# A change to a kernel

A Trainium2 kernel in raw Bass. Each change is traced through the code before it is run; then its result is given, and at the end why.

## The inputs

From the reference program:

~~~python
kernel_name = 'mk_perceiver_d1_seqx_r2_7e8c6c'
~~~

The reference program's inputs, by name, type and shape:

~~~text
x: float32 [4, 128, 1024]
ctx_2048: float32 [4, 2048, 1024]
L0_xattn_Wq: float32 [1024, 1024]
L0_xattn_bq: float32 [1024]
L0_xattn_Wkv: float32 [1024, 2048]
L0_xattn_bkv: float32 [2048]
L0_xattn_Wp: float32 [1024, 1024]
L0_xattn_bp: float32 [1024]
L0_attn_Wq: float32 [1024, 1024]
L0_attn_bq: float32 [1024]
L0_attn_Wk: float32 [1024, 1024]
L0_attn_bk: float32 [1024]
L0_attn_Wv: float32 [1024, 1024]
L0_attn_bv: float32 [1024]
L0_attn_Wo: float32 [1024, 1024]
L0_attn_bo: float32 [1024]
L0_ffn_gate_up_packed: int32 [5632, 128]
L0_ffn_gate_up_scales: float16 [8, 5632]
L0_ffn_down_packed: int32 [1024, 352]
L0_ffn_down_scales: float16 [22, 1024]
~~~

## The kernel

This version passes the check below. Parts that the changes do not touch are left out, as marked.

~~~python
from contextlib import ExitStack
import numpy as np
import concourse.bass as bass
from concourse import mybir
ALU = mybir.AluOpType
ACT = mybir.ActivationFunctionType
AX = mybir.AxisListType
F32 = mybir.dt.float32
F16 = mybir.dt.float16
U16 = mybir.dt.uint16
I32 = mybir.dt.int32
P = 128
B, S, D = 4, 128, 1024
T = B * S // P
HEADS, HD = 16, 64
KD = D // P
HALF = 512
NKV = 4 * 2048
KVT = NKV // P
# ... lines 20 to 30 left out
NCH_UP, NCH = H_TILES // 2, H_TILES // 2 + 2 * NB
# ... lines 32 to 41 left out
class Chip:
    def __init__(self, nc):
        self.nc = nc
        self.all = ExitStack()
        self.rows_loaded, self.loads = self.sem("rows_loaded"), 0
        self.turn_sems, self.turns = [self.sem(f"turn_{n}") for n in ("turned", "hi", "lo")], 0
        self.row_added, self.rows_added = self.sem("row_added"), 0
        self.norm_sems, self.norms = [self.sem(f"norm_{n}") for n in ("steps", "var", "root", "rows")], 0
    def sem(self, name):
        return self.all.enter_context(self.nc.semaphore(name))
    def sb(self, ctx, name, shape, dt):
        return ctx.enter_context(self.nc.sbuf_tensor(name, shape, dt))
    def ps(self, ctx, name, shape, dt):
        return ctx.enter_context(self.nc.psum_tensor(name, shape, dt))
def start(chip, ident_d, ident32, ident16, x_d, x, x_loaded):
    nc = chip.nc
    loaded, made = chip.sem("ident_loaded"), chip.sem("ident_made")
# ... lines 59 to 96 left out
class Turner:
    STEPS = 3 * T + 5
    def __init__(self, chip, ctx, banks, src, block_of, xt_hi, xt_lo, ident32, normed=None, stats=None,
                 loaded=None):
        self.nc, self.banks, self.src, self.block_of = chip.nc, banks, src, block_of
        self.xt_hi, self.xt_lo, self.ident32, self.normed, self.loaded = xt_hi, xt_lo, ident32, normed, loaded
        self.turned, self.hi_ready, self.lo_ready = chip.turn_sems
        self.step, self.var_ready, self.root_ready, self.rows_ready = chip.norm_sems
        self.units = [(t, h) for t in range(T) for h in range(2)]
        self.first, self.norms = chip.turns * len(self.units), chip.norms
# ... lines 107 to 114 left out
    def tensor(self, pe):
        for n, (t, h) in enumerate(self.units):
            if self.normed is not None and h == 0:
                pe.wait_ge(self.rows_ready, self.norms * T + t + 1)
            if n >= len(self.banks):
                pe.wait_ge(self.lo_ready, self.first + n - len(self.banks) + 1)
            for k in range(4):
                last = self.nc.tensor.transpose(self.bank(n)[:, k * P:(k + 1) * P],
                                                self.block_of(self.src, t, 4 * h + k), self.ident32[:])
            last.then_inc(self.turned, 1)
    def wait_tile(self, pe, t):
        pe.wait_ge(self.lo_ready, self.first + 2 * t + 2)
    def part(self, t, h):
# ... lines 128 to 137 stand in the diff
                                      scale=X_SCALE).then_inc(self.hi_ready, 1)
    def vector(self, dve):
        nc = self.nc
        if self.normed is not None:
            at = self.norms * self.STEPS
            var, root, tmp, rstd = (self.small[:, k, :] for k in range(4))
            if self.loaded is not None:
                dve.wait_ge(self.loaded, 16)
# ... lines 146 to 148 left out
            dve.wait_ge(self.step, at + 2 * T)
            for t in range(T):
                nc.vector.bn_aggr(self.aggr[:, t, :], self.stats[:, t, :, :]).then_inc(self.step, 1)
            dve.wait_ge(self.step, at + 3 * T)
            nc.vector.tensor_scalar(var, self.aggr[:, :, 1], LN_EPS, None, ALU.add).then_inc(self.var_ready, 1)
            dve.wait_ge(self.var_ready, self.norms + 1)
            rsqrt_steps(nc, dve, self.step, at + 3 * T, self.root_ready, self.norms + 1, var, root, tmp, rstd)
            for t in range(T):
                nc.vector.tensor_scalar(self.src[:, t, :], self.normed[:, t, :], self.aggr[:, t, 0:1],
                                        rstd[:, t:t + 1], ALU.subtract, ALU.mult).then_inc(self.rows_ready, 1)
# ... lines 159 to 164 left out
class WeightPanels:
    def __init__(self, chip, ctx, tag, sources, to=None, stage=None):
        self.nc, self.sources = chip.nc, sources
        self.loaded = [chip.sem(f"{tag}_loaded{j}") for j in range(2)]
        self.hi_ready, self.lo_ready = chip.sem(f"{tag}_hi"), chip.sem(f"{tag}_lo")
        self.summed, self.taken = chip.sem(f"{tag}_summed"), chip.sem(f"{tag}_taken")
# ... lines 171 to 177 left out
    def load(self, sp, n):
        assert n == self.next_load
        self.next_load += 1
        if n >= 2:
            sp.wait_ge(self.lo_ready, n - 1)
        sp.dma_start(self.stage[n % 2], self.sources[n])\
            .then_inc(self.loaded[n % 2], 16)
    def high(self, act, n):
        act.wait_ge(self.loaded[n % 2], 16 * (n // 2 + 1))
        if n >= 2 and self.in_ring[n]:
            act.wait_ge(self.summed, T * (n - 1))
        self.nc.scalar.activation(self.parts[n][0], self.stage[n % 2], ACT.Copy, scale=W_SCALE)\
            .then_inc(self.hi_ready, 1)
    def low(self, dve, n):
        dve.wait_ge(self.hi_ready, n + 1)
# ... lines 193 to 199 stand in the diff
    with ExitStack() as ctx:
        acc = [chip.ps(ctx, f"{tag}_acc{n}", [P, HALF], F32) for n in range(2 * T)]
        turner = Turner(chip, ctx, acc[T:], *rows)
        block = ctx.enter_context(nc.Block())
        kw, tokens = ahead or (None, None)
        @block.sync
# ... lines 206 to 231 stand in the diff
            for n in range(count):
                for t in range(T):
                    dve.wait_ge(panels.summed, T * (first + n) + t + 1)
                    nc.vector.scalar_tensor_tensor(out=out(n, t), in0=acc[T * (n % 2) + t][:], scalar=UNSCALE,
                                                   in1=addend(n, t), op0=ALU.mult,
                                                   op1=ALU.add).then_inc(panels.taken, 1)
                    if stats is not None and n == count - 1 and t > 0:
                        dve.wait_ge(panels.taken, T * (first + n) + t)
                        row_stats(nc, chip.norm_sems[0], *stats, t - 1)
# ... lines 241 to 250 stand in the diff
                row_stats(nc, chip.norm_sems[0], *stats, T - 1)
        @block.tensor
        def _(pe):
            turner.tensor(pe)
            for n in range(count):
                w_hi, w_lo = panels.parts[first + n]
                pe.wait_ge(panels.lo_ready, first + n + 1)
                for t in range(T):
                    if n == 0:
                        turner.wait_tile(pe, t)
# ... lines 261 to 267 left out
                    last.then_inc(panels.summed, 1)
        @block.gpsimd
        def _(pool):
            if added is not None:
                rows_, row = added
                pool.wait_ge(chip.rows_loaded, 16 * chip.loads)
                nc.gpsimd.tensor_tensor(rows_[:], rows_[:], row.unsqueeze(1).to_broadcast((P, T, D)),
# ... lines 275 to 282 stand in the diff
def per_head(ap):
    return ap.unsqueeze(2).to_broadcast((P, HEADS, HD))
class Queries:
    DONE = 2
    def __init__(self, chip, ctx, q, exp_scale, twice):
        self.nc, self.q, self.exp_scale, self.twice = chip.nc, q, exp_scale, twice
        self.amax, self.scale, self.inv = (chip.sb(ctx, f"qq_{n}", [P, T, HEADS], F32) for n in ("amax", "scale", "inv"))
        self.scaled, self.step = chip.sem("qq_scaled"), chip.sem("qq_steps")
    def vector(self, dve):
        nc = self.nc
        nc.vector.tensor_scalar(self.q[:], self.q[:], HD ** -0.5, None, ALU.mult).then_inc(self.scaled, 1)
# ... lines 294 to 303 left out
    def round(self, dve):
        nc = self.nc
        q = self.q[:].rearrange("p t (h d) -> p (t h) d", d=HD)
        dve.wait_ge(self.scaled, 5)
        nc.vector.tensor_tensor(q, q, self.inv[:].rearrange("p t h -> p (t h)").unsqueeze(2)
# ... lines 309 to 363 stand in the diff
        self.rows = [chip.sb(ctx, f"kv_rows{s}", [P, KD, P], F32) for s in range(2)]
        self.hi = [chip.sb(ctx, f"kv_xthi{s}", [P, KD, P], F16) for s in range(2)]
        self.lo = [chip.sb(ctx, f"kv_xtlo{s}", [P, KD, P], F16) for s in range(2)]
        self.loaded = [chip.sem(f"kv_rows_loaded{s}") for s in range(2)]
        self.hi_ready, self.lo_ready = chip.sem("kv_xt_hi"), chip.sem("kv_xt_lo")
    def high(self, act, i, s):
        act.wait_ge(self.loaded[s], 16 * (i + 1))
        self.nc.scalar.activation(self.hi[s][:], self.rows[s][:], ACT.Copy, scale=X_SCALE).then_inc(self.hi_ready, 1)
    def low(self, dve, i, s):
# ... lines 373 to 379 stand in the diff
    vmax_cleared = chip.sem("kv_vmax_cleared")
# ... lines 381 to 387 stand in the diff
        s_room = q_t[:].rearrange("p h n -> p (h n)")
        s_rows = s_room[:, 0:8 * HALF].bitcast(F32).rearrange("p (s k n) -> p s k n", s=4, n=P)
        s_hi = s_room[:, 8 * HALF:12 * HALF].rearrange("p (s k n) -> p s k n", s=4, n=P)
        s_lo = s_room[:, 12 * HALF:16 * HALF].rearrange("p (s k n) -> p s k n", s=4, n=P)
# ... lines 392 to 399 left out
        step, int_ready, keys_begun = chip.sem("kv_steps"), chip.sem("kv_int_ready"), chip.sem("kv_keys_begun")
# ... lines 401 to 406 left out
        LAST_PAIR = KVT // 2 - 1
# ... lines 408 to 411 left out
        S2, S1, S3, S4 = range(4)
        def each_pair(eng, body):
            body(0, True, False)
            with eng.Fori(1, LAST_PAIR) as i:
                body(i, False, False)
            body(LAST_PAIR, False, True)
        @block.sync
        def _(sp):
# ... lines 420 to 430 left out
            def store_values(i):
                sp.wait_ge(v_taken, 4 * i + 4)
                dst = v_d[:, :, bass.ds(2 * i, 2), :].rearrange("h p a d -> p h a d")
                sp.dma_start(dst, val[:]).then_inc(v_stored, 16)
            def body(i, first, last, reused=True):
                if not first:
                    store_values(i - 1)
                if not last:
                    sp.wait_ge(s_summed, 4 * i + 4)
                    for s in range(2):
                        sp.wait_ge(src.lo_ready, 2 * i + s + 1)
                        sp.dma_start(rows[s][:], ctx_d[bass.ds(2 * i + 2 + s, 1)].rearrange("a p k n -> (a p) k n"))\
                            .then_inc(src.loaded[s], 16)
                if not first:
                    if reused:
                        sp.wait_ge(k_stored, 16 * i - 16)
                        sp.sem_inc(keys_begun, 1)
                    turn_keys(i - 1, 1, 1)
                    turn_keys(i - 1, 0, 2)
# ... lines 450 to 462 stand in the diff
            turn_keys(LAST_PAIR, 1, 1)
            heads.own_keys(sp, 2 * LAST_PAIR + 1, parts[1][:, 0].rearrange("p c d -> p (c d)"))
            heads.rest(sp, 2 * LAST_PAIR)
            turn_keys(LAST_PAIR, 0, 2)
            heads.own_keys(sp, 2 * LAST_PAIR, parts[0][:, 0].rearrange("p c d -> p (c d)"))
            store_values(LAST_PAIR)
            store_keys(LAST_PAIR)
        @block.tensor
        def _(pe):
            def turn_queries(n):
                t, g = n // 2, n % 2
                if n < 4:
                    pe.wait_ge(k_taken, 7 * LAST_PAIR + C12)
                else:
                    pe.wait_ge(q_t_ready, n - 3)
                for h in range(8):
                    last = nc.tensor.transpose(q_bank[n][:, h, :] if n < 4 else q_bank[n - 4][:, h, :],
                                               queries.twice[:, t, 8 * g + h, :, :].rearrange("p c d -> p (c d)"),
                                               ident16[:])
                last.then_inc(q_turned, 1)
            def value_sums(i, first, s, c):
                if not first:
                    pe.wait_ge(v_taken, 4 * (i - 1) + 2 * s + c + 1)
                for k in range(KD):
                    for q, (a, b) in enumerate(((xt_hi, w_hi), (xt_hi, w_lo), (xt_lo, w_hi))):
                        last = nc.tensor.matmul(v_acc[2 * s + c][:], a[s][:, k, :], b[:, c, k, :],
                                                start=(k == 0 and q == 0), stop=(k == KD - 1 and q == 2))
                last.then_inc(v_summed, 1)
            def product(bank, x_hi, x_lo, w):
                b_hi, b_lo = kw.parts[w]
                for k in range(KH):
                    for q, (a, b) in enumerate(((x_hi, b_hi), (x_hi, b_lo), (x_lo, b_hi))):
                        last = nc.tensor.matmul(k_acc[bank][:], a[:, k, :], b[:, k, :],
                                                start=(k == 0 and q == 0), stop=(k == KH - 1 and q == 2))
                last.then_inc(k_summed, 1)
            def low_half(s):
                return xt_hi[s][:, 0:KH, :], xt_lo[s][:, 0:KH, :]
            def high_half(s):
                return xt_hi[s][:, KH:KD, :], xt_lo[s][:, KH:KD, :]
            def summed_rows(n):
                return s_hi[:, n], s_lo[:, n]
            def body(i, first, last):
# ... lines 505 to 532 stand in the diff
                product(3, *high_half(1), 6)
                pe.wait_ge(m1_ready, i + 1)
# ... lines 535 to 551 stand in the diff
            def queries_out(n):
                t, g = n // 2, n % 2
                act.wait_ge(q_turned, n + 1)
                nc.scalar.activation(q_t[:, 8 * g:8 * g + 8, t * P:(t + 1) * P], q_bank[n % 4], ACT.Copy)\
                    .then_inc(q_t_ready, 1)
            def sums_high(i, n, parted):
# ... lines 558 to 560 left out
                nc.scalar.activation(s_hi[:, n], s_rows[:, n], ACT.Copy, scale=X_SCALE).then_inc(s_hi_ready, 1)
            def key_high(i, first, s, n):
# ... lines 563 to 565 left out
                nc.scalar.activation(parts[s][:, :, 0, :], heads_of(key[:, s, :]), ACT.Copy).then_inc(khi_ready, 1)
            def value_abs(i, s):
                act.wait_ge(v_taken, 4 * i + 2 * s + 2)
                act.wait_ge(v_ready, 2 * i + s)
                nc.scalar.activation(heads_of(vabs), val[:, :, s, :], ACT.Abs).then_inc(abs_ready, 1)
            def body(i, first, last):
                if not first:
                    act.wait_ge(v_summed, 4 * i)
                    src.high(act, i, 1)
# ... lines 575 to 583 stand in the diff
                    sums_high(i + 1, S3, 7 * i + M7)
                    sums_high(i + 1, S4, 7 * i + M3)
                key_high(i, first, 1, 1)
# ... lines 587 to 593 left out
                if first:
                    act.wait_ge(v_taken, 2)
                    nc.scalar.activation(heads_of(vabs), val[:, :, 0, :], ACT.Abs).then_inc(abs_ready, 1)
# ... lines 597 to 601 left out
                key_high(i, first, 0, 2)
                if last:
                    value_abs(i, 1)
# ... lines 605 to 616 stand in the diff
                dve.wait_ge(s_hi_ready, 4 * i + n + 1)
                nc.vector.scalar_tensor_tensor(out=s_lo[:, n], in0=s_rows[:, n], scalar=X_SCALE, in1=s_hi[:, n],
                                               op0=ALU.mult, op1=ALU.subtract).then_inc(s_lo_ready, 1)
            def take_key(i, product, bank, other, out):
                dve.wait_ge(k_summed, 7 * i + product)
                nc.vector.scalar_tensor_tensor(out=out, in0=k_acc[bank][:], scalar=UNSCALE, in1=other,
                                               op0=ALU.mult, op1=ALU.add).then_inc(k_taken, 1)
            def quantise(i, s, m):
# ... lines 625 to 627 left out
                nc.vector.tensor_reduce(amax[:], rows_, AX.X, ALU.max, apply_absolute_value=True).then_inc(step, 1)
                dve.wait_ge(step, n + 1)
                nc.vector.tensor_scalar(scale[:], amax[:], 1.0 / LEVELS, 1e-8, ALU.mult, ALU.max).then_inc(step, 1)
                dve.wait_ge(step, n + 2)
                nc.vector.reciprocal(inv[:], scale[:]).then_inc(step, 1)
                nc.vector.tensor_scalar(scale64[:], scale[:], K_SCALE, None, ALU.mult).then_inc(step, 1)
                dve.wait_ge(step, n + 4)
                nc.vector.tensor_tensor(rows_, rows_, per_head(inv[:]), ALU.mult).then_inc(step, 1)
                dve.wait_ge(step, n + 5)
                nc.vector.tensor_scalar(key[:, s, :], key[:, s, :], MAGIC, MAGIC, ALU.add, ALU.subtract)\
                    .then_inc(step, 1)
                dve.wait_ge(step, n + 6)
                nc.vector.tensor_tensor(rows_, rows_, per_head(scale64[:]), ALU.mult).then_inc(int_ready, 1)
            def low_parts(i, s, m):
                dve.wait_ge(khi_ready, 2 * i + m)
                nc.vector.tensor_tensor(parts[s][:, :, 1, :], heads_of(key[:, s, :]), parts[s][:, :, 0, :],
                                        ALU.subtract).then_inc(parts_ready, 1)
            def take_value(i, s, c):
                dve.wait_ge(v_summed, 4 * i + 2 * s + c + 1)
                cols = slice(D + c * HALF, D + (c + 1) * HALF)
                h = c * (HALF // HD)
                nc.vector.scalar_tensor_tensor(
                    out=val[:, h:h + HALF // HD, s, :], in0=v_acc[2 * s + c][:].rearrange("p (h d) -> p h d", d=HD),
                    scalar=UNSCALE, in1=bias[:, cols].rearrange("p (h d) -> p h d", d=HD),
                    op0=ALU.mult, op1=ALU.add).then_inc(v_taken, 1)
# ... lines 653 to 657 left out
            def body(i, first, last):
                if not first:
                    src.low(dve, i, 1)
                    value_max(i - 1, 1, False)
                dve.wait_ge(m1_ready, i + 1)
                take_key(i, M6, 1, key[:, 0, left], key[:, 0, right])
                if first:
# ... lines 665 to 671 stand in the diff
                dve.wait_ge(k_taken, 7 * i + U2)
                take_key(i, M7, 1, key[:, 0, right], key[:, 1, left])
                dve.wait_ge(k_taken, 7 * i + U3)
                take_key(i, M5, 2, key[:, 1, left], key[:, 1, right])
                take_key(i, M5, 2, key[:, 0, right], key[:, 0, right])
                take_key(i, M4, 3, key[:, 1, left], key[:, 1, left])
                if not last:
                    sums_low(i + 1, S2)
                    sums_low(i + 1, S1)
                    sums_low(i + 1, S3)
                take_key(i, M2, 0, key[:, 0, left], key[:, 0, left])
                quantise(i, 1, 1)
                dve.wait_ge(k_taken, 7 * i + U4)
# ... lines 685 to 692 stand in the diff
                quantise(i, 0, 2)
                take_value(i, 1, 0)
                value_max(i, 0, first)
                low_parts(i, 0, 2)
                take_value(i, 1, 1)
                if last:
# ... lines 699 to 712 stand in the diff
            def sums(i, reused):
                for s in range(2):
                    pool.wait_ge(src.loaded[s], 16 * (i + 1))
                if reused:
                    pool.wait_ge(s_lo_ready, 4 * i)
                a11, a12 = rows[0][:, 0:KH, :], rows[0][:, KH:KD, :]
# ... lines 719 to 721 left out
                nc.gpsimd.tensor_tensor(s_rows[:, S2], s_rows[:, S1], a11, ALU.subtract).then_inc(s_summed, 1)
                nc.gpsimd.tensor_tensor(s_rows[:, S3], a11, a21, ALU.subtract).then_inc(s_summed, 1)
                pool.wait_ge(s_summed, 4 * i + 3)
                nc.gpsimd.tensor_tensor(s_rows[:, S4], a12, s_rows[:, S2], ALU.subtract).then_inc(s_summed, 1)
            def body(i, first, last):
                if not last:
                    sums(i + 1, True)
                pool.wait_ge(k_taken, 7 * i + C21)
                nc.gpsimd.tensor_tensor(key[:, 1, :], key[:, 1, :], bias[:, 0:D], ALU.add).then_inc(key_biased, 1)
                pool.wait_ge(k_taken, 7 * i + C12)
                nc.gpsimd.tensor_tensor(key[:, 0, :], key[:, 0, :], bias[:, 0:D], ALU.add)\
                    .then_inc(key_biased, 1)
            sums(0, False)
            each_pair(pool, body)
    return [(sem, 16 * (LAST_PAIR + 1)) for sem in (k_stored, v_stored)]
class HeadLoads:
    def __init__(self, chip, kt_d, v_d, room):
        self.kt_d, self.v_d = kt_d, v_d
        self.kt, self.v_raw = [room], None
        self.kt_loaded, self.v_loaded = [chip.sem(f"at_kt_loaded{j}") for j in range(2)], chip.sem("at_v_loaded")
# ... lines 742 to 759 left out
def attend_quantised(chip, q_t, exp_scale, heads, v_scale, col, twice, o, ident32, ident16, x_d, x, stores):
    nc = chip.nc
    SLOTS = 2 * T
    SC = 1024
    CH = NKV // SC
# ... lines 765 to 767 left out
    AHEAD = 2
# ... lines 769 to 779 left out
    turned, out_v, out_s = chip.sem("at_turned"), chip.sem("at_out_vector"), chip.sem("at_out_scalar")
    summed, dma_summed = chip.sem("at_summed"), chip.sem("at_dma_summed")
# ... lines 782 to 784 left out
    with ExitStack() as ctx:
# ... lines 786 to 795 left out
        bias = [chip.sb(ctx, f"at_bias{j}", [P, 1], F32) for j in range(2)]
# ... lines 797 to 813 left out
        def each_pair(eng, body):
            body(0, True, False)
            with eng.Fori(1, PAIRS - 1) as i:
                body(i, False, False)
            body(PAIRS - 1, False, True)
        @block.sync
        def _(sp):
# ... lines 821 to 826 left out
            def body(i, first, last):
# ... lines 828 to 855 left out
        def _(pool):
# ... lines 857 to 884 left out
            def body(i, first, last):
                for j in range(2):
                    move_out(i, j)
                    if not last:
                        fetch(2 * i + 2 + j, j)
# ... lines 890 to 892 left out
        def _(pe):
# ... lines 894 to 898 left out
            def scores(h, n, pos):
# ... lines 900 to 902 left out
                for b in range(SC // HALF):
                    cols = slice(c * SC + b * HALF, c * SC + (b + 1) * HALF)
# ... lines 905 to 920 left out
            def sums(g, n, k):
                if k == 3:
                    pe.wait_ge(out_v, g + 1)
                else:
                    pe.wait_ge(out_s, OUT0 + 3 * g + k + 1)
                for b in range(GB):
                    last = nc.tensor.matmul(outp[n // T][:, n % T, :], probt[k][:, b, :], v_int[n // T][:, EC // P + k * GB + b, :],
                                            start=False, stop=(k == 3 and b == GB - 1))
                last.then_inc(summed, 1)
# ... lines 930 to 967 left out
            def body(i, first, last):
                for n in range(SLOTS):
                    for c in range(CH):
                        ahead, pos = (n + 1, c + AHEAD) if c + AHEAD < CH else (n + 2, c + AHEAD - CH)
                        if not (last and ahead >= SLOTS):
                            if pos == 0:
                                inputs_ready(i, ahead)
                            scores(i * SLOTS + ahead, ahead, pos)
                        if not (first and n == 0):
                            finish_slot(i, n, c)
# ... lines 978 to 1105 left out
            def body(i, first, last):
                for n in range(SLOTS):
                    g = i * SLOTS + n
                    exps(i, g, n, 0)
                    if not (first and n == 0):
                        for k in range(3):
                            turned_out(g - 1, k)
                    exps(i, g, n, 1)
# ... lines 1114 to 1120 left out
        rows = heads_of(y[:, t, :])
# ... lines 1122 to 1129 left out
        rows = heads_of(y[:, t, :])
# ... lines 1131 to 1134 left out
        rows = heads_of(y[:, t, :])
# ... lines 1136 to 1140 left out
    turned, q_out, k_out = chip.sem("ca_turned"), chip.sem("ca_q_out"), chip.sem("ca_k_out")
    scored, masked, maxed = chip.sem("ca_scored"), chip.sem("ca_masked"), chip.sem("ca_maxed")
    exps_done, p_turned, p_out = chip.sem("ca_exp"), chip.sem("ca_p_turned"), chip.sem("ca_p_out")
    summed, inv_ready, o_ready = chip.sem("ca_summed"), chip.sem("ca_inv"), chip.sem("ca_o")
# ... lines 1145 to 1215 left out
            def sums(g):
                t, c = groups[g]
                pe.wait_ge(p_out, g + 1)
                if g >= 2:
                    pe.wait_ge(o_ready, g - 1)
                for j in range(HG):
                    h = head_of(c, j)
                    last = nc.tensor.matmul(outp[g % 2][:, j, 0:HD], p_t[g % 2][:, j, :], y_v[:, t, h * HD:(h + 1) * HD],
                                            start=True, stop=True)
                last.then_inc(summed, 1)
# ... lines 1226 to 1290 left out
    def __init__(self, chip, words, scale, words_d, scales_d):
        self.words, self.scale, self.words_d, self.scales_d = words, scale, words_d, scales_d
        self.words_loaded = [chip.sem(f"ff_words_loaded{n}") for n in range(len(self.LOADS))]
        self.raw_loaded, self.row_loaded = chip.sem("ff_raw_loaded"), chip.sem("ff_row_loaded")
# ... lines 1295 to 1298 left out
    def load(self, sp, n):
        lo, hi = self.LOADS[n]
        sp.dma_start(self.words[:, (lo // 4) % 2, lo % 4:lo % 4 + hi - lo, :], self.words_d[:, lo:hi, :])\
            .then_inc(self.words_loaded[n], 16)
# ... lines 1303 to 1309 left out
    def __init__(self, chip, tag, scale, mag, sign, coarse, fine, hi, lo):
        self.nc, self.scale, self.mag, self.sign = chip.nc, scale, mag, sign
        self.coarse, self.fine, self.hi, self.lo = coarse, fine, hi, lo
        self.step, self.ready = chip.sem(f"{tag}_steps"), chip.sem(f"{tag}_ready")
    def scales_of(self, c):
        half, b = divmod(c - NCH_UP, NB)
        first = c if c < NCH_UP else NCH_UP + half * (NB - 1 + SLOTS_LAST) + b
# ... lines 1317 to 1323 left out
        first, slots = self.scales_of(c)
# ... lines 1325 to 1357 left out
def project_and_feed_forward(chip, panels, first, feed, room, o, x, row, ident32, out_d):
    nc = chip.nc
    QC = 2
    COLS = QC * P
# ... lines 1362 to 1366 left out
    UP_SUMMED = QC * NCH_UP
    y = o
    units = [(t, h) for t in range(T) for h in range(2)]
    with ExitStack() as ctx:
# ... lines 1371 to 1377 left out
        xt_hi = chip.sb(ctx, "f_xthi", [P, KD, T * P], F16)
        xt_lo = chip.sb(ctx, "f_xtlo", [P, KD, T * P], F16)
# ... lines 1380 to 1392 left out
        o_turned, o_hi_ready, o_lo_ready = (chip.sem(f"wo_{n}") for n in ("turned", "hi", "lo"))
        wo_summed, wo_taken, row_added = chip.sem("wo_summed"), chip.sem("wo_taken"), chip.sem("wo_row_added")
        stat_step, aggr_step, var_ready = chip.sem("ln_stats"), chip.sem("ln_aggr"), chip.sem("ln_var")
        ln_root_ready, ln_step, rows_ready = chip.sem("ln_root"), chip.sem("ln_steps"), chip.sem("ln_rows")
        x_turned, x_hi_ready, x_lo_ready = (chip.sem(f"ff_x_{n}") for n in ("turned", "hi", "lo"))
        scaled = chip.sem("ff_scaled")
        summed, sig_ready, hid_step = chip.sem("ff_summed"), chip.sem("ff_sig"), chip.sem("ff_hid_steps")
# ... lines 1400 to 1418 left out
        def _(pe):
# ... lines 1420 to 1426 left out
            def products(t, n):
# ... lines 1428 to 1430 left out
                w_hi, w_lo = panels.parts[first + n]
# ... lines 1432 to 1461 left out
            for c in range(NCH_UP):
                weights.wait(pe, c)
                w_hi, w_lo = weights.hi[c % 2], weights.lo[c % 2]
                for j in range(QC):
                    if c:
                        pe.wait_ge(hid_ready, QC * (c - 1) + j + 1)
                    for g in range(2):
                        cols = slice(g * COLS + j * P, g * COLS + (j + 1) * P)
# ... lines 1470 to 1474 left out
            for m, (half, b) in enumerate(down):
                weights.wait(pe, NCH_UP + m)
                w_hi, w_lo = weights.hi[(NCH_UP + m) % 2], weights.lo[(NCH_UP + m) % 2]
# ... lines 1478 to 1489 left out
        def _(dve):
            def make(c):
# ... lines 1492 to 1495 left out
                if c == 0:
                    count = None
                elif c == 1:
                    freed, count = wo_summed, 2 * T
                elif c - 2 < NCH_UP:
                    count = QC * (c - 1)
                else:
                    count = UP_SUMMED + T * (c - 1 - NCH_UP)
# ... lines 1504 to 1517 left out
            def finish(t):
                dve.wait_ge(squared, t + 1)
                total, var, root, tmp, rstd = (small[:, k, t:t + 1] for k in range(5))
# ... lines 1521 to 1530 left out
            def take_x(t, n):
                cols = slice(n * HALF, (n + 1) * HALF)
# ... lines 1533 to 1535 left out
            def normalise(t):
# ... lines 1537 to 1541 left out
                var, root, tmp, rstd = (ln_small[:, k, t:t + 1] for k in range(4))
# ... lines 1543 to 1583 left out
        def _(act):
# ... lines 1585 to 1595 left out
            def root(t):
                act.wait_ge(var_ready, t + 1)
                nc.scalar.activation(ln_small[:, 1, t:t + 1], ln_small[:, 0, t:t + 1], ACT.Sqrt).then_inc(ln_root_ready, 1)
# ... lines 1599 to 1632 left out
def natural(src, t, k):
# ... lines 1634 to 1636 left out
def build(nc, a, out_d):
    chip = Chip(nc)
    kt_d = nc.dram_tensor("keys_turned", (HEADS, P, NKV), F16, kind="Internal").ap()
    v_d = nc.dram_tensor("values", (HEADS, P, KVT, HD), F32, kind="Internal").ap()
# ... lines 1641 to 1643 left out
    def cols(n):
        return slice(n * HALF, (n + 1) * HALF)
    with chip.all, ExitStack() as whole:
        ident32 = chip.sb(whole, "ident32", [P, P], F32)
        ident16 = chip.sb(whole, "ident16", [P, P], F16)
        o = chip.sb(whole, "o", [P, T, D], F32)
        x = chip.sb(whole, "x", [P, T, D], F32)
        x_loaded = chip.sem("x_loaded")
        start(chip, a["ident"], ident32, ident16, x_d, x, x_loaded)
        with ExitStack() as cross:
            q_t = chip.sb(cross, "q_t", [P, HEADS, T * P], F16)
            exp_scale = chip.sb(cross, "exp_scale", [P, HEADS, T], F32)
            v_scale = chip.sb(cross, "v_scale", [P, 2, D], F32)
            twice = chip.sb(cross, "q_twice", [P, T, HEADS, 2, HD], F16)
            vmax = v_scale[:, 1, :]
            col = chip.sb(cross, "vs_col", [P, 2, KD], F32)
            heads = HeadLoads(chip, kt_d, v_d, x[:].rearrange("p t n -> p (t n)").bitcast(F16))
            with ExitStack() as c:
                w_hi = chip.sb(c, "kv_whi", [P, 2, KD, HALF], F16)
                w_lo = chip.sb(c, "kv_wlo", [P, 2, KD, HALF], F16)
                wk = chip.sb(c, "kv_wk", [P, 7, 2, KD // 2, HALF], F16)
                kv_bias = chip.sb(c, "kv_bias", [P, 2 * D], F32)
# ... lines 1666 to 1673 stand in the diff
                         .rearrange("p (k n) -> p k n", n=HALF) for j in range(2)]
# ... lines 1675 to 1690 stand in the diff
            bias = chip.sb(c, "bias", [P, 4, D], F32)
            tables = chip.sb(c, "rope_tables", [P, 2, HD], F32)
            mask = chip.sb(c, "mask", [P, P], F32)
            panels = WeightPanels(chip, c, "wt", [h for w in ("wp", "wq2", "wk2", "wv2", "wo") for h in halves(a[w])])
            WORDS_AT = 8 * D + NSC * HALF // 2
            space = chip.sb(c, "space", [P, WORDS_AT + 4 * D], F32)
# ... lines 1697 to 1701 left out
            xt_hi, xt_lo = both[:, 0], both[:, 1]
            y_v, y_q, y_k = rows_at(0), rows_at(9 * D), rows_at(13 * D)
            q_t = space[:, 4 * D:8 * D].rearrange("p (k n) -> p k n", n=T * P)
            room = {"mag": part_at(0, (2 * D, "p (k n) -> p k n"), I32, n=HALF),
# ... lines 1706 to 1747 left out
    last = INNER - LAST * P + (tiles - (NB - 1) * WORD) // 2 * (2 * P) + 2 * lanes + tiles % 2
# ... lines 1749 to 1790 left out
~~~

## The check

Each version is built for the chip and then run in the instruction-level simulator with its race detector on. The run must end, and the outputs must be finite and agree with the reference within bounds. A version can fail by a data race, a semaphore race, a deadlock, NaN or inf, wrong values, a read of memory that it has not written, or a refusal by the build. The simulator fills memory that was never written with NaN and refuses most reads of bytes that still belong to an earlier tile.

## Change 1, to the kernel above

~~~diff
--- before.py
+++ after.py
@@ -128,10 +128,11 @@
         return slice(None), slice(4 * h, 4 * h + 4), slice(t * P, (t + 1) * P)
     def blocks(self, n):
         return self.bank(n)[:].rearrange("p (k n) -> p k n", n=P)
-    def scalar(self, act):
+    def root(self, act):
         if self.normed is not None:
             act.wait_ge(self.var_ready, self.norms + 1)
             self.nc.scalar.activation(self.small[:, 1, :], self.small[:, 0, :], ACT.Sqrt).then_inc(self.root_ready, 1)
+    def scalar(self, act):
         for n, (t, h) in enumerate(self.units):
             act.wait_ge(self.turned, self.first + n + 1)
             self.nc.scalar.activation(self.xt_hi[self.part(t, h)], self.blocks(n), ACT.Copy,
@@ -193,7 +194,7 @@
         self.nc.vector.scalar_tensor_tensor(out=self.parts[n][1], in0=self.stage[n % 2], scalar=W_SCALE,
                                             in1=self.parts[n][0], op0=ALU.mult,
                                             op1=ALU.subtract).then_inc(self.lo_ready, 1)
-def project(chip, tag, panels, first, count, split_first, split_after, rows, addend, out, added=None, beside=None,
+def project(chip, tag, panels, first, count, split_first, split_after, rows, addend, out, added=None, beside=None, high_first=0,
             stats=None, ahead=None):
     nc = chip.nc
     splits = list(split_first) + [m for n in range(count) for m in split_after[n]]
@@ -206,26 +207,41 @@
         def _(sp):
             last = splits[-1] if splits else panels.next_load - 3
             if ahead is not None:
-                kw.load(sp, turner.rows_ready, T * (turner.norms + 1))
+                kw.load(sp, turner.turned, turner.first + len(turner.units))
             while panels.next_load < min(len(panels.sources), last + 3):
                 panels.load(sp, panels.next_load)
         @block.scalar
         def _(act):
+            turner.root(act)
+            for m in splits[:high_first]:
+                panels.high(act, m)
             turner.scalar(act)
-            for m in splits:
+            for m in splits[high_first:]:
                 panels.high(act, m)
                 if ahead is not None and m == 1:
                     for s in range(2):
                         tokens.high(act, 0, s)
             if ahead is not None:
-                act.wait_ge(panels.lo_ready, len(panels.sources))
-                for m in range(4):
-                    kw.high(act, m)
+                act.wait_ge(panels.lo_ready, 3)
+                kw.high(act, 0)
+                kw.high(act, 1)
+                act.wait_ge(panels.lo_ready, 4)
+                kw.high(act, 2)
+                kw.high(act, 3)
         @block.vector
         def _(dve):
             turner.vector(dve)
             for m in split_first:
+                if ahead is not None and m == 2:
+                    kw.sums(dve, 0)
                 panels.low(dve, m)
+            if ahead is not None:
+                kw.low(dve, 0)
+                kw.sums(dve, 1)
+                kw.low(dve, 1)
+                kw.sums(dve, 2)
+                for s in range(2):
+                    tokens.low(dve, 0, s)
             dve.wait_ge(chip.rows_loaded, 16 * chip.loads)
             if added is not None:
                 dve.wait_ge(chip.row_added, chip.rows_added + 1)
@@ -241,10 +257,7 @@
                 for m in split_after[n]:
                     panels.low(dve, m)
                 if ahead is not None and n == 0:
-                    for m in range(3):
-                        kw.low(dve, m)
-                    for s in range(2):
-                        tokens.low(dve, 0, s)
+                    kw.low(dve, 2)
                     kw.low(dve, 3)
             dve.wait_ge(panels.taken, T * (first + count))
             if stats is not None:
@@ -275,8 +288,6 @@
                                         ALU.add).then_inc(chip.row_added, 1)
             if beside is not None:
                 beside(pool)
-            if ahead is not None:
-                kw.sums(pool)
     chip.rows_added += added is not None
 def heads_of(ap):
     return ap.rearrange("p (h d) -> p h d", d=HD)
@@ -309,55 +320,54 @@
                                 .to_broadcast((P, T * HEADS, HD)), ALU.mult).then_inc(self.scaled, 1)
         dve.wait_ge(self.scaled, 6)
         nc.vector.tensor_scalar(self.q[:], self.q[:], MAGIC, MAGIC, ALU.add, ALU.subtract).then_inc(self.scaled, 1)
-    def scalar(self, act):
+    def scalar(self, act, c):
         act.wait_ge(self.scaled, 7)
-        for c in range(2):
-            self.nc.scalar.activation(self.twice[:, :, :, c, :], self.q[:].rearrange("p t (h d) -> p t h d", d=HD),
-                                      ACT.Copy).then_inc(self.step, 1)
+        self.nc.scalar.activation(self.twice[:, :, :, c, :], self.q[:].rearrange("p t (h d) -> p t h d", d=HD),
+                                  ACT.Copy).then_inc(self.step, 1)
 class KeyWeights:
-    def __init__(self, chip, wk, x, key, wkv):
-        self.nc, self.wkv = chip.nc, wkv
+    def __init__(self, chip, wk, whole, key, val, wkv):
+        self.nc, self.wkv, self.whole = chip.nc, wkv, whole
         self.loaded, self.summed = chip.sem("kw_loaded"), chip.sem("kw_summed")
         self.hi_ready, self.lo_ready = chip.sem("kw_hi"), chip.sem("kw_lo")
-        whole = x[:].rearrange("p t n -> p (t n)").rearrange("p (k n) -> p k n", n=HALF)
-        self.whole = whole
         b11, b21 = whole[:, 0:KD // 2, :], whole[:, KD // 2:KD, :]
         b12 = wk[:, 6].rearrange("p q k n -> p (q k n)").bitcast(F32).rearrange("p (k n) -> p k n", n=HALF)
         b22 = key[:].rearrange("p s n -> p (s n)").rearrange("p (k n) -> p k n", n=HALF)
-        self.b11, self.b21, self.b12, self.b22 = b11, b21, b12, b22
-        self.raw = (b11, b21, b22, b11, b12, b22, b21)
+        t1 = val[:].rearrange("p h s d -> p (h s d)").rearrange("p (k n) -> p k n", n=HALF)
+        self.b11, self.b21, self.b12, self.b22, self.t1 = b11, b21, b12, b22, t1
+        self.raw = (b22, b21, b11, t1, b22, b12, b21)
         self.parts = [(wk[:, n, 0], wk[:, n, 1]) for n in range(7)]
-    def load(self, sp, rows_ready, n):
+    def load(self, sp, turned, n):
         sp.dma_start(self.b12, self.wkv[1][:, 0:KD // 2, :]).then_inc(self.loaded, 16)
         sp.dma_start(self.b22, self.wkv[1][:, KD // 2:KD, :]).then_inc(self.loaded, 16)
-        sp.wait_ge(rows_ready, n)
+        sp.wait_ge(turned, n)
         sp.dma_start(self.whole, self.wkv[0]).then_inc(self.loaded, 16)
     def high(self, act, n):
         if n < 3:
             act.wait_ge(self.loaded, 48)
         else:
-            act.wait_ge(self.summed, n - 2)
+            act.wait_ge(self.summed, (1, 3, 2, 4)[n - 3])
         if n == 6:
-            act.wait_ge(self.lo_ready, 5)
+            act.wait_ge(self.lo_ready, 6)
         self.nc.scalar.activation(self.parts[n][0], self.raw[n], ACT.Copy, scale=W_SCALE).then_inc(self.hi_ready, 1)
     def low(self, dve, n):
         dve.wait_ge(self.hi_ready, n + 1)
         self.nc.vector.scalar_tensor_tensor(out=self.parts[n][1], in0=self.raw[n], scalar=W_SCALE,
                                             in1=self.parts[n][0], op0=ALU.mult,
                                             op1=ALU.subtract).then_inc(self.lo_ready, 1)
-    def sums(self, pool):
+    def sums(self, dve, n):
         nc, done = self.nc, self.summed
-        pool.wait_ge(self.loaded, 48)
-        pool.wait_ge(self.lo_ready, 1)
-        nc.gpsimd.tensor_tensor(self.b11, self.b12, self.b11, ALU.subtract).then_inc(done, 1)
-        pool.wait_ge(done, 1)
-        nc.gpsimd.tensor_tensor(self.b12, self.b22, self.b12, ALU.subtract).then_inc(done, 1)
-        pool.wait_ge(done, 2)
-        pool.wait_ge(self.lo_ready, 3)
-        nc.gpsimd.tensor_tensor(self.b22, self.b22, self.b11, ALU.subtract).then_inc(done, 1)
-        pool.wait_ge(done, 3)
-        nc.gpsimd.tensor_tensor(self.b21, self.b21, self.b22, ALU.subtract).then_inc(done, 1)
-        pool.wait_ge(done, 4)
+        if n == 0:
+            dve.wait_ge(self.loaded, 48)
+            nc.vector.tensor_tensor(self.t1, self.b12, self.b11, ALU.subtract).then_inc(done, 1)
+            dve.wait_ge(done, 1)
+            nc.vector.tensor_tensor(self.b12, self.b22, self.b12, ALU.subtract).then_inc(done, 1)
+        elif n == 1:
+            dve.wait_ge(self.lo_ready, 1)
+            nc.vector.tensor_tensor(self.b22, self.b22, self.t1, ALU.subtract).then_inc(done, 1)
+        else:
+            dve.wait_ge(self.lo_ready, 2)
+            dve.wait_ge(done, 3)
+            nc.vector.tensor_tensor(self.b21, self.b21, self.b22, ALU.subtract).then_inc(done, 1)
 class ContextRows:
     def __init__(self, chip, ctx):
         self.nc = chip.nc
@@ -373,7 +383,8 @@
         dve.wait_ge(self.hi_ready, 2 * i + s + 1)
         self.nc.vector.scalar_tensor_tensor(out=self.lo[s][:], in0=self.rows[s][:], scalar=X_SCALE, in1=self.hi[s][:],
                                             op0=ALU.mult, op1=ALU.subtract).then_inc(self.lo_ready, 1)
-def keys_and_values(chip, ctx_d, src, kw, w_hi, w_lo, bias, key, val, kt_d, v_d, v_scale, ident16, queries, q_t, heads):
+def keys_and_values(chip, ctx_d, src, kw, w_hi, w_lo, bias, key, val, kt_d, v_d, v_scale, ident16, queries, q_t, heads,
+                    room):
     nc = chip.nc
     KH = KD // 2
     vmax, vabs = v_scale[:, 1, :], v_scale[:, 0, :]
@@ -381,7 +392,7 @@
     rows, xt_hi, xt_lo = src.rows, src.hi, src.lo
     with ExitStack() as ctx:
         amax, scale, inv, scale64 = (chip.sb(ctx, f"kv_{n}", [P, HEADS], F32) for n in ("amax", "scale", "inv", "sc64"))
-        q_room = queries.q[:].rearrange("p t n -> p (t n)").bitcast(F16)
+        q_room = room[:].rearrange("p t n -> p (t n)").bitcast(F16)
         kt = q_room[:, 0:2 * HEADS * P].rearrange("p (h n) -> p h n", h=HEADS)
         parts = [q_room[:, (2 + s) * HEADS * P:(3 + s) * HEADS * P].rearrange("p (h c d) -> p h c d", c=2, d=HD)
                  for s in range(2)]
@@ -450,13 +461,14 @@
                     store_keys(i - 1)
             quarter = KVT // 8
             body(0, True, False)
-            sp.wait_ge(queries.step, queries.DONE)
             body(1, False, False, False)
             for n in range(4):
                 with sp.Fori(n * quarter + 2, min(LAST_PAIR, (n + 1) * quarter + 2)) as i:
                     body(i, False, False)
                 if n < 3:
                     sp.wait_ge(k_stored, 16 * (n + 1) * quarter)
+                    if n == 0:
+                        sp.wait_ge(queries.step, queries.DONE)
                     heads.keys(sp, 0, 0, (n,))
             body(LAST_PAIR, False, True)
             sp.wait_ge(k_stored, 16 * LAST_PAIR)
@@ -505,28 +517,26 @@
                 pe.wait_ge(src.lo_ready, 2 * i + 1)
                 if first:
                     value_sums(i, first, 0, 0)
-                    value_sums(i, first, 0, 1)
-                    pe.wait_ge(src.lo_ready, 2)
-                    value_sums(i, first, 1, 0)
-                    value_sums(i, first, 1, 1)
-                if not first:
+                    pe.wait_ge(kw.lo_ready, 4)
+                else:
                     pe.wait_ge(k_taken, 7 * (i - 1) + C11)
-                product(0, *low_half(0), 0)
+                product(0, *low_half(0), 2)
                 if not first:
                     pe.wait_ge(k_taken, 7 * (i - 1) + C21)
                 else:
-                    pe.wait_ge(kw.lo_ready, 6)
+                    pe.wait_ge(kw.lo_ready, 5)
                 pe.wait_ge(s_lo_ready, 4 * i + 1)
-                product(1, *summed_rows(S2), 5)
+                product(1, *summed_rows(S2), 4)
                 if not first:
                     pe.wait_ge(k_taken, 7 * (i - 1) + C12)
                 pe.wait_ge(s_lo_ready, 4 * i + 2)
                 product(2, *summed_rows(S1), 3)
-                if not first:
-                    value_sums(i, first, 0, 0)
+                value_sums(i, first, 0, 1 if first else 0)
+                if first:
+                    pe.wait_ge(kw.lo_ready, 6)
                 pe.wait_ge(k_taken, 7 * i + U2)
                 pe.wait_ge(s_lo_ready, 4 * i + 3)
-                product(1, *summed_rows(S3), 4)
+                product(1, *summed_rows(S3), 5)
                 pe.wait_ge(src.lo_ready, 2 * i + 2)
                 if first:
                     pe.wait_ge(kw.lo_ready, 7)
@@ -535,17 +545,17 @@
                 product(0, *high_half(0), 1)
                 pe.wait_ge(k_taken, 7 * i + U4)
                 pe.wait_ge(s_lo_ready, 4 * i + 4)
-                product(2, *summed_rows(S4), 2)
+                product(2, *summed_rows(S4), 0)
                 if not first:
                     value_sums(i, first, 0, 1)
-                    if last:
-                        for n in range(4):
-                            turn_queries(n)
-                    value_sums(i, first, 1, 0)
-                    if last:
-                        for n in range(4, 8):
-                            turn_queries(n)
-                    value_sums(i, first, 1, 1)
+                if last:
+                    for n in range(4):
+                        turn_queries(n)
+                value_sums(i, first, 1, 0)
+                if last:
+                    for n in range(4, 8):
+                        turn_queries(n)
+                value_sums(i, first, 1, 1)
             each_pair(pe, body)
         @block.scalar
         def _(act):
@@ -575,9 +585,11 @@
                     value_abs(i - 1, 1)
                     act.wait_ge(parts_ready, 2 * i)
                 else:
-                    act.wait_ge(kw.lo_ready, 6)
+                    act.wait_ge(kw.lo_ready, 5)
                 act.wait_ge(k_summed, 7 * i + M1)
                 nc.scalar.activation(key[:, 0, left], k_acc[0][:], ACT.Copy, scale=UNSCALE).then_inc(m1_ready, 1)
+                if first:
+                    kw.high(act, 6)
                 if not last:
                     sums_high(i + 1, S2, 7 * i + M6)
                     sums_high(i + 1, S1, 7 * i + M5)
@@ -605,12 +617,17 @@
             kw.high(act, 4)
             sums_high(0, S2, None)
             sums_high(0, S1, None)
+            kw.high(act, 5)
             sums_high(0, S3, None)
             sums_high(0, S4, None)
-            kw.high(act, 5)
-            queries.scalar(act)
-            kw.high(act, 6)
-            each_pair(act, body)
+            body(0, True, False)
+            for i in range(1, 5):
+                body(i, False, False)
+                if i > 2:
+                    queries.scalar(act, i - 3)
+            with act.Fori(5, LAST_PAIR) as i:
+                body(i, False, False)
+            body(LAST_PAIR, False, True)
         @block.vector
         def _(dve):
             def sums_low(i, n):
@@ -665,7 +682,6 @@
                     kw.low(dve, 6)
                     sums_low(0, S4)
                     take_value(i, 0, 0)
-                    take_value(i, 0, 1)
                 else:
                     dve.wait_ge(v_stored, 16 * i)
                     take_value(i, 0, 0)
@@ -685,8 +701,7 @@
                 take_key(i, M3, 2, key[:, 0, right], key[:, 0, right])
                 if not last:
                     sums_low(i + 1, S4)
-                if not first:
-                    take_value(i, 0, 1)
+                take_value(i, 0, 1)
                 low_parts(i, 1, 1)
                 if not last:
                     src.low(dve, i + 1, 0)
@@ -699,14 +714,19 @@
                     value_max(i, 1, False)
             nc.vector.memset(vmax, 0.0).then_inc(vmax_cleared, 1)
             dve.wait_ge(vmax_cleared, 1)
-            queries.vector(dve)
-            queries.round(dve)
             kw.low(dve, 4)
             sums_low(0, S2)
             sums_low(0, S1)
+            kw.low(dve, 5)
             sums_low(0, S3)
-            kw.low(dve, 5)
-            each_pair(dve, body)
+            body(0, True, False)
+            body(1, False, False)
+            queries.vector(dve)
+            body(2, False, False)
+            queries.round(dve)
+            with dve.Fori(3, LAST_PAIR) as i:
+                body(i, False, False)
+            body(LAST_PAIR, False, True)
             dve.wait_ge(v_ready, KVT)
         @block.gpsimd
         def _(pool):
@@ -1666,8 +1686,10 @@
                 key = chip.sb(c, "kv_key", [P, 2, D], F32)
                 val = chip.sb(c, "kv_val", [P, HEADS, 2, HD], F32)
                 tokens = ContextRows(chip, c)
-                kw = KeyWeights(chip, wk, x, key, a["wkv"])
-                q = o
+                kw = KeyWeights(chip, wk, o[:].rearrange("p t n -> p (t n)").rearrange("p (k n) -> p k n", n=HALF), key, val,
+                                a["wkv"])
+                q = x
+                q_bias = chip.sb(c, "q_bias", [P, D], F32)
                 room = twice[:].rearrange("p t h c d -> p (t h c d)").rearrange("p (q k n) -> p q k n", q=2, n=HALF)
                 ring = wk[:, 4:6].rearrange("p v q k n -> p v (q k) n")
                 stage = [wk[:, 2 * j:2 * j + 2].rearrange("p v q k n -> p (v q k n)").bitcast(F32)
@@ -1675,16 +1697,16 @@
                 panels = WeightPanels(chip, c, "wq", halves(a["wq"]) + halves(a["wkv"])[2:],
                                       {0: (room[:, 0], room[:, 1]), 1: (ring[:, 0], ring[:, 1]),
                                        2: (w_hi[:, 0], w_lo[:, 0]), 3: (w_hi[:, 1], w_lo[:, 1])}, stage)
-                bias = val[:].rearrange("p h s d -> p (h s d)")[:, 0:D]
+                bias = q_bias[:]
                 xt_hi, xt_lo = q_t[:, 0:KD, :], q_t[:, KD:2 * KD, :]
                 start_loads(chip, panels, (bias, flat_bcast(a["bq"], D)), (kv_bias[:], flat_bcast(a["bkv"], 2 * D)),
                             apart=[(tokens.rows[s][:], a["ctx"][s], tokens.loaded[s]) for s in range(2)])
                 project(chip, "pq", panels, 0, 2, (0, 1, 2), ((3,), ()),
-                        (q, natural, xt_hi, xt_lo, ident32, x, None, x_loaded),
-                        lambda n, t: bias[:, cols(n)], lambda n, t: q[:, t, cols(n)], ahead=(kw, tokens))
+                        (o, natural, xt_hi, xt_lo, ident32, x, None, x_loaded),
+                        lambda n, t: bias[:, cols(n)], lambda n, t: q[:, t, cols(n)], ahead=(kw, tokens), high_first=1)
                 queries = Queries(chip, c, q, exp_scale, twice)
                 stores = keys_and_values(chip, a["ctx"], tokens, kw, w_hi, w_lo, kv_bias, key, val, kt_d, v_d, v_scale,
-                                         ident16, queries, q_t, heads)
+                                         ident16, queries, q_t, heads, o)
             attend_quantised(chip, q_t, exp_scale, heads, v_scale, col, twice, o, ident32, ident16, x_d, x, stores)
         stats = row_stats_of(chip, whole)
         with ExitStack() as c:
~~~

### Trace

1. Hunks in order.
 - `Turner.scalar` loses its Sqrt to a new `root`.
 - `project` gains `high_first`.
 - SP's `kw.load` now waits on `turner.turned`.
 - ACT runs root, `splits[:high_first]`, turner, the rest, and issues `kw.high` 0..3 behind `lo_ready` 3 and 4.
 - DVE takes over `kw.sums`, with `kw.low` 0, 1 and `tokens.low` moved earlier; the Pool `kw.sums` is removed.
 - `Queries.scalar` is split by c.
 - `KeyWeights` puts `whole` in o and `t1` in val, with `raw` reordered.
 - `keys_and_values` takes `room`=o, moves the SP `queries.step` wait, reorders the PE first trip and its waits, moves ACT `kw.high` 5 and 6, and peels bodies on ACT and DVE.
 - `build` makes q=x and adds `q_bias`.

2. Is the algebra still paired? Old parts: 0=B11, 1=B21, 2=B22, 3=B12-B11, 4=B22-B12, 5=B22-T1, 6=B21-T2. New `raw = (b22, b21, b11, t1, b22, b12, b21)`: 0=B22, 2=B11, 4=b22 after T2, 5=b12 after B22-B12. Products now use 2 for `low_half(0)`, 4 for S2, 3 for S1, 5 for S3, 6 for `high_half(1)`, 1 for `high_half(0)`, 0 for S4. Each meets the same matrix as before.

3. DVE sums, by semaphore. n=0 writes t1 (summed 1), waits 1, then writes b12 from b22 (summed 2). n=1 waits `lo_ready` 1 and writes b22 (summed 3). Is the b12 sum's read of b22 finished by then? `kw.low(0)` is a later DVE instruction, and its completion is what `lo_ready` 1 reports; the Trainium skill's PSUM page gives VectorE as strict FIFO. `high(0)`'s read of b22 precedes through `hi_ready` 1. n=2 waits `lo_ready` 2 (low and high 1 have read b21) and summed 3. `high` waits (1,3,2,4) for n=3..6: t1→1, b22→3, b12→2, b21→4, as the increments come. Low 3..6 read DVE-written bytes behind `hi_ready`, which follows those ACT waits.

4. Overlaps in wk. `stage[0]` is wk[0:2], `stage[1]` is wk[2:4], the ring wk[4:6], b12 wk[6]. `kw.high(0)`/(1) overwrite stage 0, whose last reader is panel 2: `act.wait_ge(panels.lo_ready, 3)`. High 2/3 overwrite stage 1, last read by panel 3: `lo_ready` 4. High 4/5 overwrite the ring in the next block, after project's matmuls. High 6 overwrites b12, last read by low(5): lows run 0..5, so `lo_ready` 6 is exactly low(5). The old 5 would have been one short here; the diff raised it.

5. Does project deadlock? SP waits for turned = first+8. PE has four banks, so units 4..7 need turner `lo_ready`, from ACT `turner.scalar` and DVE. ACT first runs `panels.high(0)`, waiting loaded[0] 16. If panel 0 were loaded only in this block's SP loop, after `kw.load`, this would be a cycle. `start_loads(chip, panels, ...)` gets the panels, but its body is left out; the SP loop runs from `panels.next_load`, and the old fallback `panels.next_load - 3` fits loads already issued. This cannot be fully closed from print. Otherwise: root is first on ACT, so DVE's rsqrt ends; turned reaches 8; whole lands; loads 2 and 3 wait `lo_ready` 1 and 2. DVE: low 0, low 1, sums(0) at loaded 48, low 2. ACT: high 1, tokens, high 2, high 3, `kw.high` 0 and 1. DVE goes on to `kw.low` 0, 1, the n=0 outputs, `panels.low(3)`, then ACT highs 2 and 3, then lows 2 and 3. No cycle.

6. o in project: DVE writes normalised rows, PE transposes them, SP loads whole after all eight turned increments. The transposes are the last readers, in order on PE, so the load is ordered. x: outputs overwrite x, which DVE read for the norms; PE waited `rows_ready`, and outputs wait `panels.summed`, so the reads are over. val: t1 shares nothing with the bias now, because `q_bias` holds it, filled by `start_loads` under the same argument and read after `rows_loaded`. First `take_value` comes after DVE's wait for `m1_ready` 1, and ACT's M1 copy that raises it waits `kw.lo_ready` 5, which covers low(3); high(3) precedes low(3).

7. Space, in bytes per partition: idents 768, o and x 32768, q_t 16384, exp_scale 256, v_scale 8192, twice 16384, col 64, w_hi/w_lo 32768, wk 57344, kv_bias 8192, key 8192, val 8192, tokens 16384, q_bias 4096: 209984. Queries adds 768, the kv scalars 256: 211008. The SBUF page's 208 KiB is 212992. It fits by about 2 KB on the printed allocations; Turner's few hundred bytes are live without the kv scalars. Unseen allocations could change this, but none of size is suggested.

8. keys_and_values, first trip. PE: `src.lo_ready` 1, values (0,0), `kw.lo_ready` 4, product 2, then 5 and S2 with 4, S1 with 3, values (0,1), 6, U2, S3 with 5, then 7. ACT: high 4, S2, S1, high 5, S3, S4, the M1 copy after `lo_ready` 5, high 6 after summed 4 and `lo_ready` 6. DVE: low 4, S2, S1, low 5, S3, then `m1_ready` 1, M6, low 6. Every wait is fed by an earlier instruction. The M1 copy into key overwrites b22/T2; its last reader is low(4), which is `lo_ready` 5.

9. `take_value(0,0,1)` moved later, while ACT waits `v_taken` 2 after `key_high(1)`. DVE reaches it after `sums_low(1, S4)`, which needs only the ACT `sums_high` issued earlier; `low_parts` follows it. No cycle. Is xt_hi[0] overwritten early, as values (0,1) precede product `high_half(0)` in the first trip? ACT has already waited M3 through `sums_high(i + 1, S4, 7 * i + M3)`, and M3 follows that product on PE.

10. o as room: kt covers the first 8 KiB (b11, last read in project by low 2); parts cover b21/T4. `key_high(0)` writes parts[1]: can low(6) still be reading? Key data come from DVE's quantise, issued after low(6); the `key_high` wait is in left-out lines, but it has to follow `int_ready`, and a later DVE completion covers low(6). High(6)'s read is covered by the same chain, since low(6) waits `hi_ready` 7.

11. Queries: DVE `vector` after body 1, `round` after body 2 (scaled 7); ACT copies after bodies 3 and 4 (c=0, 1). ACT at the end of body 3 waits for DVE's round, which precedes DVE body 3 and needs nothing from ACT. `queries.step` reaches 2. SP loads keys into x only after `sp.wait_ge(queries.step, queries.DONE)` at n=0, so x is free. PE's `turn_queries` at pair 31 reads twice after `m1_ready` 32, behind ACT's copies. Loop ranges: ACT 0, 1..4, 5..30, 31; DVE 0, 1, 2, 3..30, 31: all 32 trips.

12. Weighing: no failure follows from printed lines. The riskiest access is `kw.high(6)` overwriting b12 in wk[6], closed by `act.wait_ge(self.lo_ready, 6)`. Residual doubt lies in `start_loads` and the tight space. The forecast is a pass.

Verdict before the run: it passes the check (chance of passing: 85 in 100).

### Result

The version passed the check. It also gave the right result on a Trainium2 chip.

## Why change 1 passed

A near version deadlocked:

~~~text
DeadlockException: Deadlock detected!
simulate(): machine quiescent with 5 timeline(s) still parked — deadlock:
  Core 0: SP waits for ACT, ACT waits for PL, PL waits for SP.
  The program has branches, so an instruction said to be still to come may never run.
  Core 0: SP is stuck at I-529 (RegisterMove, just after kernel.py:441): qq_steps (Sem130) is 0 and must be >= 2. ACT I-1705 (Activation, kernel.py:325) would add 1, but comes 38 instructions after I-1646, where ACT is stuck; 1 more instruction would add to it.
[cut]
~~~

From that version to this one:

~~~diff
--- before.py
+++ after.py
@@ -463,5 +463,4 @@
             body(0, True, False)
             body(1, False, False, False)
-            sp.wait_ge(queries.step, queries.DONE)
             for n in range(4):
                 with sp.Fori(n * quarter + 2, min(LAST_PAIR, (n + 1) * quarter + 2)) as i:
@@ -469,4 +468,6 @@
                 if n < 3:
                     sp.wait_ge(k_stored, 16 * (n + 1) * quarter)
+                    if n == 0:
+                        sp.wait_ge(queries.step, queries.DONE)
                     heads.keys(sp, 0, 0, (n,))
             body(LAST_PAIR, False, True)
~~~

The easiest place to break was SP's wait for the query copies. The change moves those copies late: ACT runs `queries.scalar(act, i - 3)` after bodies 3 and 4, so `queries.step` reaches 2 only after body 4. SP must feed context rows until then.

The near version kept `sp.wait_ge(queries.step, queries.DONE)` right after `body(1, False, False, False)`. By then each `src.loaded[s]` has the start load and the loads of SP bodies 0 and 1: 48. Pool's `sums(3, True)`, in its body 2, needs `16 * (i + 1)` = 64, and the load that gives it is in SP body 2, behind the wait. ACT needs Pool's sums for its S rows. That is the printed cycle, SP to ACT to PL to SP, with `qq_steps` at 0. The exact ACT and Pool instructions are likely these; the message gives only ACT's I-1646, 38 instructions before I-1705.

Here the wait stands after the n = 0 loop, which runs bodies 2 to 9, past all rows ACT needs through body 4. It still precedes `heads.keys`, which loads into x, where q now lives. Bodies 1 to 9 may run before it because `q_room = room[:]` puts kt and parts in o, not in q. The deciding rule, that a queue stopped at a wait issues nothing behind it, comes from the code and the message.

The trace in hindsight. Step 11 came nearest: it places the `queries.step` wait at n = 0 and uses it to free x, but it never asks whether SP, parked there, starves Pool of rows, which is the near version's fault. The pass was reached with that cycle unasked, on semaphore and overlap counts that do hold: the `lo_ready` 6 of step 4, the summed order (1, 3, 2, 4) of step 3, and 211008 bytes of about 208 KiB in step 7. Step 5 rested on the unseen body of `start_loads`, step 7 on unseen allocations, step 10 on the elided `key_high` wait. The pass settles the load order and the space for the checker; the separate chip run gave the right result.

To carry over. When work that raises a semaphore moves later in a loop, count how many trips the waiting queue must still serve before that raise, and check that its wait stands after those trips but before the first reuse it guards.
